# A change to a kernel

A Trainium2 kernel in raw Bass. Each change is traced through the code before it is run; then its result is given, and at the end why.

## The inputs

The reference program's inputs, by name, type and shape:

~~~text
x: float32 [6250, 256]
src: int32 [100000]
dst: int32 [100000]
edge_weight: float32 [100000]
L0_gnn_eps: float32 [1]
L0_gnn_W1: float32 [256, 256]
L0_gnn_b1: float32 [256]
L0_gnn_g1: float32 [256]
L0_gnn_be1: float32 [256]
L0_gnn_W2: float32 [256, 256]
L0_gnn_b2: float32 [256]
L0_gnn_g2: float32 [256]
L0_gnn_be2: float32 [256]
L0_ffn_Wr: float32 [256, 8]
L0_ffn_br: float32 [8]
L0_ffn_ln_g: float32 [8, 256]
L0_ffn_ln_b: float32 [8, 256]
L0_ffn_W1: float32 [8, 256, 1024]
L0_ffn_b1: float32 [8, 1024]
L0_ffn_W2: float32 [8, 1024, 256]
L0_ffn_b2: float32 [8, 256]
L1_gnn_c1_w1: float32 [256, 256]
L1_gnn_c1_b1: float32 [256]
L1_gnn_c1_w2: float32 [256, 256]
L1_gnn_c1_b2: float32 [256]
L1_gnn_c1_g: float32 [256]
L1_gnn_c1_b: float32 [256]
L1_gnn_bn1_g: float32 [256]
L1_gnn_bn1_b: float32 [256]
L1_gnn_c2_w1: float32 [256, 256]
L1_gnn_c2_b1: float32 [256]
L1_gnn_c2_w2: float32 [256, 256]
L1_gnn_c2_b2: float32 [256]
L1_gnn_c2_g: float32 [256]
L1_gnn_c2_b: float32 [256]
L1_gnn_bn2_g: float32 [256]
L1_gnn_bn2_b: float32 [256]
L1_ffn_sW1: float32 [256, 256]
L1_ffn_sb1: float32 [256]
L1_ffn_sW2: float32 [256, 128]
L1_ffn_sb2: float32 [128]
L1_ffn_sW3: float32 [128, 256]
L1_ffn_sb3: float32 [256]
L1_ffn_eW1: float32 [4, 256, 128]
L1_ffn_eb1: float32 [4, 128]
L1_ffn_eW2: float32 [4, 128, 64]
L1_ffn_eb2: float32 [4, 64]
L1_ffn_eW3: float32 [4, 64, 256]
L1_ffn_eb3: float32 [4, 256]
L1_ffn_gW: float32 [256, 4]
L1_ffn_gb: float32 [4]
~~~

## The kernel

This version passes the check below. Parts that the changes do not touch are left out, as marked.

~~~python
from contextlib import ExitStack
import numpy as np
import concourse.bass as bass
from concourse import mybir
F32 = mybir.dt.float32
I32 = mybir.dt.int32
I16 = mybir.dt.int16
BF16 = mybir.dt.bfloat16
ALU = mybir.AluOpType
ACT = mybir.ActivationFunctionType
AX = mybir.AxisListType
P = 128
N = 6250
D = 256
KD = D // P
NB = 50
FULL = N // P
REST = N - FULL * P
BLK = 2 * P
NJ = NB // 2
LAST = N - (NJ - 1) * BLK
EDGES = 100000
SRC, DST, WEIGHT = range(3)
EPT = 784
G = 4
# ... lines 26 to 28 left out
RING = 7
# ... lines 30 to 32 left out
COPIES = 3
# ... lines 34 to 45 left out
COLS = SPARE // P
# ... lines 47 to 50 left out
def take(eng, sem, n=1):
    eng.wait_ge(sem, n)
    eng.sem_inc(sem, -n)
def chain(eng, ins, sem):
    ins.then_inc(sem, 1)
    take(eng, sem)
# ... lines 57 to 61 left out
        def sb(what, shape, dt=F32):
            return ctx.enter_context(nc.sbuf_tensor(f"{tag}_{what}", shape, dt))
        def sem(what):
            used.append(nc.alloc_semaphore(f"{tag}_{what}"))
            return used[-1]
# ... lines 67 to 72 left out
def carve(area, start, shape):
    size = int(np.prod(shape))
    v = area[:, start:start + size]
    if len(shape) == 2:
        v = v.rearrange("p (a b) -> p a b", b=shape[1])
    if len(shape) == 3:
        v = v.rearrange("p (a b c) -> p a b c", b=shape[1], c=shape[2])
    return v
# ... lines 81 to 85 left out
        af = flat(c.A)
# ... lines 87 to 91 left out
        at = 3 * size + ZERO
# ... lines 93 to 100 left out
        pads, consts, spare_made, floats, made, v = (sem(n) for n in ("pads", "consts", "spare_made", "floats", "made", "v"))
        list_turned, list_copied, edges_asked = sem("list_turned"), sem("list_copied"), sem("edges_asked")
# ... lines 103 to 229 left out
def scattered_sum(nc, c, a):
# ... lines 231 to 233 left out
    def run(block, sb, sem):
        tf = flat(c.T)
        msg = carve(tf, 0, (LR * G, D))
        at = MSG + LR * GE // 2
# ... lines 238 to 249 left out
        v, small = sem("v"), sem("small")
# ... lines 251 to 408 left out
        def _(dve):
# ... lines 410 to 423 left out
            def pick(g, s, key):
                take(dve, pick_free[s])
                for j in range(G):
                    ins = ts(picks[s][:, j, :], c.iota[:], key(j), c.edges[:, WEIGHT, bass.ds(g * G + j, 1)], ALU.is_equal, ALU.mult)
# ... lines 428 to 489 left out
def finish_stats(dve, act_go, act_done, c, v, at=slice(0, NB)):
    begin_stats(dve, act_go, c, v, at)
    finish_roots(dve, act_done, c, v, at)
def norm_block(act, c, out, j):
    for q in range(2):
        t = j * 2 + q
        ins = act.activation(out[:, q, :], tile_at(c.X, t), ACT.Identity,
# ... lines 497 to 504 left out
def segment_sum(nc, c, edges, take_from, add_to, ranges, next_slot, next_w):
    def run(block, sb, sem):
# ... lines 507 to 533 left out
        def _(act):
# ... lines 535 to 538 left out
            def scale(q, h):
                act.wait_ge(landed[h], q * (16 * G) + 16 * G)
                for j in range(G):
                    m = msg[:, h * G + j, :]
                    ins = act.activation(m, m, ACT.Identity, scale=edge[:, h, WEIGHT, j:j + 1])
# ... lines 544 to 573 left out
        def _(dve):
            def matrices(h, skip, s):
                cols = c.iota[:][:, None, :].to_broadcast([P, G, P])
                keys = edge[:, h, add_to, :][:, :, None].to_broadcast([P, G, P])
                if skip is None:
                    ins = dve.tensor_tensor(hot[:, s], cols, keys, ALU.is_equal)
                else:
                    ins = dve.scalar_tensor_tensor(hot[:, s], cols, c.first[:, bass.ds(skip, 1)], keys, ALU.add, ALU.is_equal)
# ... lines 582 to 595 left out
            with dve.Fori(0, NG // RING) as q:
                last = None
                for h in range(RING):
# ... lines 599 to 602 left out
                    last = (h, *node_tiles(mybir.EngineType.DVE, q * RING + h))
                finish(*last)
    stage(nc, run, "segment_sum")
def blocks(eng, body):
# ... lines 607 to 630 left out
def pair(sem, name):
    return [sem(f"{name}{s}") for s in range(2)]
def cols_block(c, j):
    return c.T[:, :, bass.ds(j * BLK, BLK)]
def pcols(c, name, n=KD, skip=0):
    at = c.pat[name][0] + skip
    return c.pcol[:, at:at + n]
def turn_to_cols(pe, c, row, turn):
    for s in range(2):
        for k in range(KD):
            mm = pe.transpose(turn[:, k * BLK + s * P:k * BLK + (s + 1) * P], row[:, s, k * P:(k + 1) * P], c.ident[:])
    return mm
def store_cols(act, c, j, src, bias):
    for m in range(KD):
        ins = act.activation(c.T[:, m, bass.ds(j * BLK, BLK)], src[:, m * BLK:(m + 1) * BLK], ACT.Identity,
                             bias=bias[:, m:m + 1])
    return ins
def apply_affine(act, c, out, src, func):
    for m in range(KD):
        ins = act.activation(out[:, m, :], src[:, m, :], func, bias=c.affine[:, 1, m:m + 1], scale=c.affine[:, 0, m:m + 1])
# ... lines 651 to 657 left out
def stats_blocks(dve, c, stats, stored):
    def one(j, n):
        take(dve, stored)
        for m in range(KD):
            ins = dve.bn_stats(stats[:, m, bass.ds(j, 1), :].rearrange("p a s -> p (a s)"), c.T[:, m, bass.ds(j * BLK, n)])
# ... lines 663 to 676 left out
def summed_product(nc, c, w, w_ready, bias, gamma, beta):
    CH = 2
    NC = -(-NJ // CH)
    RC = 4 if COPIES == 3 else 3
    def run(block, sb, sem):
        row = [sb(f"row{s}", [P, 2, D]) for s in range(2)]
        stats, agg = sb("stats", [P, KD, NJ, 6]), sb("agg", [P, KD, 2])
        grown = sb("grown", [P, NB])
        part = [carve(flat(c.A), r * COPIES * CH * BLK * KD, (COPIES, CH * BLK * KD)) for r in range(RC)]
        turn, out = c.ps[0:2], c.ps[2:4]
# ... lines 687 to 706 left out
        def _(act):
            def copy(j):
                s = j % 2
                take(act, turned[s])
                act.sem_inc(row_free[s], 1)
                if j % CH == CH - 1:
                    act.sem_inc(part_free[j // CH % RC], 1)
                act.copy(cols_block(c, j), turn[s][:].rearrange("p (k n) -> p k n", k=KD)).then_inc(in_t, 1)
# ... lines 715 to 727 left out
        def _(pe):
            def turn_sum(j):
                s, last = j % 2, part_of(j)[:, COPIES - 1, :]
# ... lines 731 to 809 left out
def norm_product(nc, c, w, w_ready, bias, gamma, beta):
    def run(block, sb, sem):
# ... lines 812 to 814 left out
        normed, prod, out_free = sem("normed"), pair(sem, "prod"), pair(sem, "out_free")
# ... lines 816 to 830 left out
        def _(dve):
            stat = stats_blocks(dve, c, stats, stored)
            def store(j, s, n=BLK):
                take(dve, prod[s])
                for m in range(KD):
                    ins = dve.tensor_scalar(c.T[:, m, bass.ds(j * BLK, BLK)], out[s][:, m * BLK:(m + 1) * BLK],
# ... lines 837 to 867 left out
def norm_to_rows(nc, c, residual):
    def run(block, sb, sem):
        col = [sb(f"col{s}", [P, KD, BLK]) for s in range(2)]
        sum_ = [sb(f"sum{s}", [P, 2, D]) for s in range(2)]
        turn = c.ps[0:2]
# ... lines 873 to 916 left out
def message_rows(nc, c, w, w_ready, b_dram, from_x):
    def run(block, sb, sem):
        bias = sb("bias", [P, D])
        col = [sb(f"col{s}", [P, KD, BLK]) for s in range(2)]
        row = [sb(f"row{s}", [P, 2, D]) for s in range(2)]
        rows = c.A
        turn, out = c.ps[0:2], c.ps[2:4]
        w_in, v, go, done, kept, stored = (sem(n) for n in ("w_in", "v", "go", "done", "kept", "stored"))
        h_out, stats_ready, row_free = sem("h_out"), sem("stats_ready"), pair(sem, "row_free")
        row_ready, turned, col_ready, col_free = (pair(sem, n) for n in ("row_ready", "turned", "col_ready", "col_free"))
        prod, out_free, added = pair(sem, "prod"), pair(sem, "out_free"), sem("added")
        @block.sync
        def _(sp):
            sp.dma_start(bias[:], b_dram[None, :].to_broadcast([P, D])).then_inc(w_in, 16)
# ... lines 931 to 937 left out
        def _(act):
            if from_x:
                root(act, go, done, c.rstd)
                take(act, stats_ready)
                def norm(j, s):
                    take(act, row_free[s])
                    norm_block(act, c, row[s], j).then_inc(row_ready[s], 1)
            else:
                def norm(j, s):
                    take(act, col_free[s])
                    apply_affine(act, c, col[s], cols_block(c, j), ACT.Relu).then_inc(col_ready[s], 1)
# ... lines 949 to 954 left out
        def _(pe):
            def turn_rows(s):
                take(pe, row_ready[s])
                turn_to_cols(pe, c, row[s], turn[s]).then_inc(turned[s], 1)
# ... lines 959 to 972 left out
        def _(dve):
            def copy(s):
                take(dve, turned[s])
                take(dve, col_free[s])
                dve.sem_inc(row_free[s], 1)
                dve.tensor_copy(col[s][:], turn[s][:].rearrange("p (k n) -> p k n", k=KD)).then_inc(col_ready[s], 1)
# ... lines 979 to 1003 left out
def router(nc, c, a, wr_name, br_name, ne, moe):
    HB, HR = 5, 3
    XC = 10
    def run(block, sb, sem):
        wr, br = sb("wr", [P, KD, ne]), sb("br", [P, ne])
        row = [sb(f"row{s}", [P, 2, D]) for s in range(2)]
# ... lines 1010 to 1012 left out
        logit, prob, eid, cand, pick1, pick2 = (carve(work, i * n3, (NB, ne)) for i in range(6))
        small = [carve(work, 6 * n3 + i * NB, (NB,)) for i in range(12)]
        top, total, p1, p2, first, q1, q2 = small[:7]
        tot, cum, cum2, pos = (carve(work, 3600 + i * n3, (NB, ne)) for i in range(4))
        turn, lg = c.ps[0:2], c.ps[2:4]
        w_in, v, go, done, mlp_in = (sem(n) for n in ("w_in", "v", "go", "done", "mlp_in"))
        row_ready, turned, col_ready, col_free, lg_ready = (pair(sem, n) for n in ("row_ready", "turned", "col_ready", "col_free", "lg_ready"))
        iota_done, exp_go, exp_done, kept = (sem(n) for n in ("iota_done", "exp_go", "exp_done", "kept"))
        rank_go, rank_done = sem("rank_go"), sem("rank_done")
        in_t, stats_ready, row_free = sem("in_t"), sem("stats_ready"), pair(sem, "row_free")
# ... lines 1023 to 1028 left out
        slots = sb("slots", [P, COLS]) if moe else None
# ... lines 1030 to 1034 left out
        scale2_ready, x_ready, x_out = sem("scale2_ready"), sem("x_ready"), sem("x_out")
        end, endi = sb("end", [P, E8]), sb("endi", [P, E8], I32)
        base, end_last = sb("base", [P, E8]), sb("end_last", [P, 1])
# ... lines 1038 to 1040 left out
        def _(sp):
            sp.dma_start(wr[:], a[wr_name].rearrange("(k p) n -> p k n", p=P)).then_inc(w_in, 16)
            sp.dma_start(br[:], a[br_name][None, :].to_broadcast([P, ne])).then_inc(w_in, 16)
            sp.wait_ge(w_in, 32)
            if moe:
                tokens = c.xn_dram.rearrange("(p t) d -> p (t d)", t=NB)
                for q in range(NB // XC):
                    sp.wait_ge(x_ready, q + 1)
# ... lines 1049 to 1055 left out
            else:
                loads, _ = mlp_weights(c, a)
                for view, source in loads:
                    sp.dma_start(view, source).then_inc(mlp_in, 16)
                sp.wait_ge(mlp_in, 16 * len(loads))
# ... lines 1061 to 1075 left out
        def _(act):
# ... lines 1077 to 1080 left out
            def norm(j, s):
                take(act, row_free[s])
                norm_block(act, c, row[s], j).then_inc(row_ready[s], 1)
# ... lines 1084 to 1092 left out
            act.activation(prob, logit, ACT.Exp).then_inc(exp_done, 1)
            if moe:
                act.wait_ge(scale2_ready, 1)
                for t in range(NB):
                    ins = act.activation(c.A[:, t, :], c.X[:, t, :], ACT.Identity,
                                         bias=shift2[:, t:t + 1], scale=scale2[:, t:t + 1])
                    if t % XC == XC - 1:
                        ins.then_inc(x_ready, 1)
# ... lines 1101 to 1105 left out
        def _(pe):
            def turn_rows(s):
                take(pe, row_ready[s])
                turn_to_cols(pe, c, row[s], turn[s]).then_inc(turned[s], 1)
            def logits(j, s):
# ... lines 1111 to 1115 left out
                mm.then_inc(lg_ready[s], 1)
            pe.wait_ge(w_in, 32)
            ahead(pe, turn_rows, logits)
            if moe:
                take(pe, rank_go)
                pe.matmul(c.ps[4][:, 0:n3], c.upper[:], cand.rearrange("p t e -> p (t e)"), start=True, stop=True)
                pe.matmul(c.ps[5][:, 0:n3], c.ones[:], cand.rearrange("p t e -> p (t e)"), start=True, stop=True).then_inc(rank_done, 1)
# ... lines 1123 to 1131 left out
        def _(dve):
# ... lines 1133 to 1143 left out
            def copy(s):
                take(dve, turned[s])
                dve.sem_inc(row_free[s], 1)
                if not moe:
                    take(dve, col_free[s])
                chain(dve, dve.tensor_copy(col[s][:], turn[s][:].rearrange("p (k n) -> p k n", k=KD)), v)
                dve.sem_inc(col_ready[s], 1)
                if not moe:
                    dve.sem_inc(in_t, 1)
            def read(j, s):
                take(dve, lg_ready[s])
                for q in range(2):
                    tt(logit[:, bass.ds(j * 2 + q, 1), :].rearrange("p t e -> p (t e)"),
                       lg[s][:, q * ne:(q + 1) * ne], br[:], ALU.add).then_inc(v, 1)
# ... lines 1158 to 1168 left out
            tt(logit, logit, bcast(top, ne), ALU.subtract).then_inc(exp_go, 1)
# ... lines 1170 to 1204 left out
            tt(cand, pick1, pick2, ALU.add).then_inc(rank_go, 1)
# ... lines 1206 to 1209 left out
            step = 1
# ... lines 1211 to 1246 left out
            for q in range(n2 // HB):
# ... lines 1248 to 1251 left out
                for u in range(HB):
                    n = q * HB + u
                    ins = ts(hot_tile[r][:, u, :], tiles[:], both(column)[:, n:n + 1], both(value)[:, n:n + 1], ALU.is_equal, ALU.mult)
                ins.then_inc(hot_ready[r], 1)
# ... lines 1256 to 1263 left out
            ts(over[:], full[:], float(SPARE + TOKEN_ROWS), -float(TOKEN_ROWS), ALU.is_ge, ALU.mult).then_inc(v, 1)
# ... lines 1265 to 1269 left out
def expert_ffn(nc, c, a):
    SLOTS = SLOTS_FFN
    LOADS = 4 * 16
    last_step = lambda eng: eng.value_load(c.last_step[0:1, 0:1], min_val=STEPS_MIN - 1, max_val=MT // SLOTS - 1)
    def run(block, sb, sem):
        tf, af = flat(c.T), flat(c.A)
# ... lines 1276 to 1286 left out
        turn, ph, py = c.ps[0], c.ps[1:3], c.ps[3:5]
        slots = lambda name: [sem(f"{name}{s}") for s in range(SLOTS)]
# ... lines 1289 to 1294 left out
        def _(sp):
            def load(i, s):
# ... lines 1297 to 1301 left out
                sp.dma_start(b2[s], one(a["L0_ffn_b2"]).to_broadcast([P, D])).then_inc(slot_in[s], 16)
# ... lines 1303 to 1311 left out
        def _(pool):
# ... lines 1313 to 1324 left out
            last = last_step(pool)
# ... lines 1326 to 1333 left out
            for s in range(SLOTS):
                pool.wait_ge(y_out[s], last * 32 + 32)
# ... lines 1336 to 1346 left out
        def _(pe):
            def turn_x(q, s):
                pe.wait_ge(rows_in[s], q * 32 + 32)
                turn_to_cols(pe, c, xs[s], turn).then_inc(turned, 1)
# ... lines 1351 to 1371 left out
            last = last_step(pe)
# ... lines 1373 to 1378 left out
        def _(dve):
# ... lines 1380 to 1408 left out
            last = last_step(dve)
# ... lines 1410 to 1418 left out
def combine_message(nc, c, w, w_ready, b_dram):
    PARTS = ((0, 6), (6, 16), (16, 26), (26, 38), (38, 50))
    WIDE = 12
    def run(block, sb, sem):
        bias, one = sb("bias", [P, D]), sb("one", [P, P], BF16)
        pieces, left, third, part = sb("pieces", [P, 2, D], BF16), sb("left", [P, D]), sb("third", [P, D], BF16), sb("part", [P, D])
# ... lines 1425 to 1427 left out
        row = [sb(f"row{s}", [P, 2, D]) for s in range(2)]
        turn, out = c.ps[0:2], c.ps[2:4]
        b_in, v, go, done, stored, h_out = (sem(n) for n in ("b_in", "v", "go", "done", "stored", "h_out"))
        y_in, y_free, stats_ready = pair(sem, "y_in"), pair(sem, "y_free"), [sem(f"stats_ready{n}") for n in range(len(PARTS))]
        row_ready, turned, col_ready, row_free, col_free = (pair(sem, n) for n in ("row_ready", "turned", "col_ready", "row_free", "col_free"))
        prod, out_free, one_made = pair(sem, "prod"), pair(sem, "out_free"), sem("one_made")
        made = sem("made")
        @block.sync
        def _(sp):
# ... lines 1437 to 1443 left out
            sp.dma_start(bias[:], b_dram[None, :].to_broadcast([P, D])).then_inc(b_in, 16)
# ... lines 1445 to 1453 left out
        def _(pool):
            tt, ts = pool.tensor_tensor, pool.tensor_scalar
            for n in range(3):
                ts(mask[:, n:n + 1], c.node[:, 0:1], float(n * 32), None, ALU.is_equal).then_inc(made, 1)
            pool.memset(one[:], 1.0).then_inc(made, 1)
# ... lines 1459 to 1461 left out
            tt(left[:], bias[:], third[:], ALU.subtract).then_inc(made, 1)
            ts(part[:], third[:], mask[:, 0:1], None, ALU.mult).then_inc(made, 1)
            take(pool, made, 2)
            chain(pool, pool.tensor_copy(third[:], left[:]), made)
            tt(left[:], left[:], third[:], ALU.subtract).then_inc(made, 1)
            ts(bias[:], third[:], mask[:, 1:2], None, ALU.mult).then_inc(made, 1)
            take(pool, made, 2)
            tt(part[:], part[:], bias[:], ALU.add).then_inc(made, 1)
            ts(left[:], left[:], mask[:, 2:3], None, ALU.mult).then_inc(made, 1)
            take(pool, made, 2)
            chain(pool, tt(part[:], part[:], left[:], ALU.add), made)
            for q in range(2):
                pool.tensor_copy(pieces[:, q, :], part[:]).then_inc(one_made, 1)
        @block.scalar
        def _(act):
            def normed(j):
# ... lines 1478 to 1484 left out
                norm_block(act, c, row[s], j).then_inc(row_ready[s], 1)
            def turn_copy(j):
# ... lines 1487 to 1491 left out
                act.copy(col[s][:], turn[s][:].rearrange("p (k n) -> p k n", k=KD)).then_inc(col_ready[s], 1)
# ... lines 1493 to 1508 left out
        def _(pe):
            def turn_rows(j):
                s = j % 2
                take(pe, row_ready[s])
                turn_to_cols(pe, c, row[s], turn[s]).then_inc(turned[s], 1)
# ... lines 1514 to 1532 left out
        def _(dve):
# ... lines 1534 to 1537 left out
            for n, (lo, hi) in enumerate(PARTS):
                r = n % 2
                take(dve, y_in[r], 32)
                for k in range(2):
                    for t in range(lo, hi):
                        ins = dve.scalar_tensor_tensor(c.X[:, t, :], y[r][:, k, (t - lo) * D:(t - lo + 1) * D], c.pick[:, t, k:k + 1],
                                                       c.X[:, t, :], ALU.mult, ALU.add)
                    chain(dve, ins, v)
# ... lines 1546 to 1552 left out
                begin_stats(dve, go, c, v, slice(lo, hi))
                if n == 0 or n == len(PARTS) - 1:
                    close(n)
    stage(nc, run, "combine_message")
SH2, EN, EH1, EH2 = 128, 4, 128, 64
EP = EN // 2
def mlp_weights(c, a):
    af = flat(c.A)
# ... lines 1561 to 1612 stand in the diff
        def _(sp):
            sp.dma_start(wr[:], a["L1_ffn_gW"].rearrange("(k p) n -> p k n", p=P)).then_inc(w_in, 16)
# ... lines 1615 to 1620 stand in the diff
                             c.X[:, j * 2:j * 2 + 2, :]).then_inc(written, 16)
            sp.wait_ge(stored, NJ)
            sp.dma_start(out_dram[FULL * P:N, :], c.X[0:REST, FULL, :]).then_inc(written, 16)
            sp.wait_ge(written, 16 * NJ)
            sp.wait_ge(w_in, 32)
            sp.wait_ge(mlp_in, 16 * len(loads))
        @block.gpsimd
# ... lines 1628 to 1643 stand in the diff
                        t = b * 2 + q
# ... lines 1645 to 1650 stand in the diff
                if b is None:
                    return
                s = b % 2
                if b >= 2:
                    take(act, sum_free[s])
                norm_block(act, c, sum_[s], b).then_inc(residual_ready[s], 1)
                if b >= 2:
                    take(act, cols_free[s])
# ... lines 1659 to 1670 stand in the diff
            def first_exp(w):
                take(act, exp_go)
                act.activation(prob[:, 0:w, :], prob[:, 0:w, :], ACT.Exp).then_inc(exp_done, 1)
            def second_exp(w):
                take(act, exp_go)
                for q in small[5:7]:
                    act.activation(q[:, 0:w], q[:, 0:w], ACT.Exp).then_inc(exp_done, 1)
            def upper():
                take(act, up_ready)
                b, e = pcols(c, "L1_ffn_sb1"), pcols(c, "L1_ffn_eb1", EN)
                for m in range(KD):
                    act.activation(h1[:, m, :], up[0][:, m * BLK:(m + 1) * BLK], ACT.Relu, bias=b[:, m:m + 1])
                for i in range(EN):
                    ins = act.activation(e1[:, i, :], up[1 + i // 2][:, i % 2 * BLK:(i % 2 + 1) * BLK], ACT.Relu, bias=e[:, i:i + 1])
                ins.then_inc(up_done, 1)
            def lower():
                take(act, low_ready)
                b, e = pcols(c, "L1_ffn_sb2", 1), pcols(c, "L1_ffn_eb2", EP)
# ... lines 1689 to 1710 stand in the diff
                    i = j - lo
                    adds, steps = tail_slot(p, i)
                    ahead_adds, _ = tail_slot(p, i + 1) if j + 1 < hi else tail_slot(p + 1, 0)
                    topping = i == hi - lo - 1 and p < last
                    w = 2 * (TAIL_PARTS[p + 1][1] - TAIL_PARTS[p + 1][0]) if p < last else 0
                    lower()
                    if topping:
                        if p + 2 <= last:
                            part_root(p + 2)
                        first_exp(w)
                    step(*steps("A"))
                    rows_ahead(adds("D"))
                    if j + 1 < NJ:
                        upper()
                    if topping:
# ... lines 1726 to 1735 stand in the diff
                if b is None:
                    return
                s = b % 2
                take(pe, cols_ready[s])
                take(pe, six_free)
                for q in range(2):
                    for k in range(KD):
                        mm = pe.transpose(six[:, q * D + k * P:q * D + (k + 1) * P], col[s][:, k, q * P:(q + 1) * P], c.ident[:])
                mm.then_inc(turned, 1)
# ... lines 1745 to 1762 stand in the diff
                for m in range(KD):
                    for k in range(KD):
                        pe.matmul(up[0][:, m * BLK:(m + 1) * BLK], sw1[:, k, m * P:(m + 1) * P], x[:, k, :],
                                  start=(k == 0), stop=(k == KD - 1))
            def upper_experts(j):
                x = cols_block(c, j)
                for i in range(EN):
                    for k in range(KD):
# ... lines 1771 to 1803 stand in the diff
                    mm.then_inc(res_ready, 1)
# ... lines 1805 to 1825 stand in the diff
                        upper_experts(j + 1)
                    step(*steps("B"))
                    third(0)
                    step(*steps("E"))
# ... lines 1830 to 1836 stand in the diff
        @block.vector
        def _(dve):
            tt = dve.tensor_tensor
            top, total, p1, p2, first, q1, q2 = small
            def rows_added(b):
                if b is None:
                    return
                s, x = b % 2, c.X[:, b * 2:b * 2 + 2, :]
                take(dve, residual_ready[s])
                take(dve, turned)
                dve.sem_inc(cols_free[s], 1)
                chain(dve, tt(sum_[s][:], sum_[s][:], six[:].rearrange("p (t d) -> p t d", t=2), ALU.add), v_dve)
                dve.sem_inc(six_free, 1)
                chain(dve, dve.scalar_tensor_tensor(x, sum_[s][:], 0.0, x, ALU.max, ALU.add), v_dve)
                dve.sem_inc(sum_free[s], 1)
                for q in range(2):
                    stat_tile(dve, c, b * 2 + q)
# ... lines 1854 to 1860 stand in the diff
                lo, hi = TAIL_PARTS[p]
                dve.drain().then_inc(v_dve, 1)
                take(dve, v_dve)
                begin_stats(dve, go, c, v_dve, slice(lo * 2, hi * 2))
            def roots(p):
                lo, hi = TAIL_PARTS[p]
                finish_roots(dve, done, c, v_dve, slice(lo * 2, hi * 2))
                dve.sem_inc(normed, 1)
            def maxima(p):
                lo, hi = TAIL_PARTS[p]
                w = 2 * (hi - lo)
                here = logit[:, lo * 2:hi * 2, :]
                chain(dve, dve.tensor_reduce(top[:, 0:w], here, AX.X, ALU.max), v_dve)
                tt(prob[:, 0:w, :], here, bcast(top[:, 0:w], ne), ALU.subtract).then_inc(exp_go, 1)
            def choices(p):
                w = 2 * (TAIL_PARTS[p][1] - TAIL_PARTS[p][0])
# ... lines 1877 to 1890 left out
                tt(q1[:, 0:w], p1[:, 0:w], p1[:, 0:w], ALU.subtract).then_inc(v_dve, 1)
                tt(q2[:, 0:w], p2[:, 0:w], p1[:, 0:w], ALU.subtract).then_inc(v_dve, 1)
                take(dve, v_dve, 2)
                dve.sem_inc(exp_go, 1)
            def gates(p):
                lo, hi = TAIL_PARTS[p]
# ... lines 1897 to 1899 left out
                chain(dve, tt(t, q1[:, 0:w], q2[:, 0:w], ALU.add), v_dve)
                chain(dve, dve.reciprocal(t, t), v_dve)
                for pick, q in ((pick1, q1), (pick2, q2)):
                    chain(dve, tt(q[:, 0:w], q[:, 0:w], t, ALU.mult), v_dve)
                    chain(dve, tt(pick[:, 0:w, :], pick[:, 0:w, :], bcast(q[:, 0:w], ne), ALU.mult), v_dve)
                chain(dve, tt(c.gate[:, lo * 2:hi * 2, 0:ne], pick1[:, 0:w, :], pick2[:, 0:w, :], ALU.add), v_dve)
                dve.sem_inc(gated, 1)
            def gate_hidden():
                take(dve, low_done)
                take(dve, wide_ready)
                e = e2.rearrange("p u n -> p (u n)")
# ... lines 1911 to 1934 stand in the diff
                for j in range(lo, hi):
                    i = j - lo
# ... lines 1937 to 1946 stand in the diff
                    result(j)
                    step(*steps("C"))
                    rows_added(adds("D"))
                    step(*steps("D"))
                    if i == hi - lo - 2 and p < last:
                        maxima(p + 1)
                        if p + 2 <= last:
                            sums(p + 2)
    stage(nc, run, "last_rows_and_mlp")
def build(nc, a, out_dram):
    c = Chip()
    c.pat = {}
    at = 0
# ... lines 1960 to 1967 left out
    for name, at, rows in (("L0_ffn_ln_g", P, KD * E8), ("L0_ffn_ln_b", P + KD * E8, KD * E8),
                           ("L0_ffn_b1", P + 2 * KD * E8, KH * E8)):
# ... lines 1970 to 1977 left out
    with ExitStack() as ctx:
        def sb(name, shape, dt=F32):
            return ctx.enter_context(nc.sbuf_tensor(name, shape, dt))
        c.X, c.A = sb("X", [P, NB, D]), sb("A", [P, NB, D])
# ... lines 1982 to 1984 left out
        c.ident, c.upper, c.ones = (sb(n, [P, P]) for n in ("ident", "upper", "ones"))
# ... lines 1986 to 1996 left out
        c.gate, c.pick = sb("gate", [P, NB, 5]), sb("pick", [P, NB, 2])
# ... lines 1998 to 2001 left out
        c.ps = [ctx.enter_context(nc.psum_tensor(f"bank{i}", [P, 512], F32)) for i in range(8)]
# ... lines 2003 to 2032 left out
~~~

## The check

Each version is built for the chip and then run in the instruction-level simulator with its race detector on. The run must end, and the outputs must be finite and agree with the reference within bounds. A version can fail by a data race, a semaphore race, a deadlock, NaN or inf, wrong values, a read of memory that it has not written, or a refusal by the build. The simulator fills memory that was never written with NaN and refuses most reads of bytes that still belong to an earlier tile.

## Change 1, to the kernel above

~~~diff
--- before.py
+++ after.py
@@ -1561,52 +1561,56 @@
     sw1, sw2, sw3 = carve(af, 0, (KD, D)), carve(af, 512, (KD, SH2)), carve(af, 768, (D,))
     ew1 = carve(af, 1024, (EN, KD, EH1))
     ew2, ew3 = carve(af, 2048, (EN, EH2)), carve(af, 2304, (EP, D))
-    b3 = carve(af, 2816, (D,))[0:EN + 1]
     loads = [(sw1, a["L1_ffn_sW1"].rearrange("(k p) n -> p k n", p=P)),
              (sw2, a["L1_ffn_sW2"].rearrange("(k p) n -> p k n", p=P)),
              (sw3, a["L1_ffn_sW3"]),
-             (ew2, a["L1_ffn_eW2"].rearrange("e h g -> h e g")),
-             (b3[0:EN], a["L1_ffn_eb3"]), (b3[EN:EN + 1], a["L1_ffn_sb3"][None, :])]
+             (ew2, a["L1_ffn_eW2"].rearrange("e h g -> h e g"))]
     loads += [(ew3[:, u], a["L1_ffn_eW3"][2 * u:2 * u + 2].rearrange("v g o -> (v g) o")) for u in range(EP)]
     loads += [(ew1[:, e], a["L1_ffn_eW1"][e].rearrange("(k p) h -> p k h", p=P)) for e in range(EN)]
-    return loads, (sw1, sw2, sw3, ew1, ew2, ew3, b3)
-TAIL_PARTS = ((0, 4), (4, 8), (8, 12), (12, 16), (16, 20), (20, NJ))
+    return loads, (sw1, sw2, sw3, ew1, ew2, ew3)
+TAIL_PARTS = ((0, 4), (4, 9), (9, 15), (15, 23), (23, NJ))
 POINTS = ("A", "B", "E", "C", "D")
 def tail_slot(p, i):
     blocks_of = lambda n: range(*TAIL_PARTS[n]) if n < len(TAIL_PARTS) else range(0)
-    adds = dict(zip([(u, at) for u in range(3) for at in "AD"], blocks_of(p + 2)))
-    steps = dict(zip([(u, at) for u in range(3) for at in POINTS],
+    slots = range(len(blocks_of(p)) - 1)
+    adds = dict(zip([(u, at) for u in slots for at in "AD"], blocks_of(p + 2)))
+    steps = dict(zip([(u, at) for u in slots for at in POINTS],
                      [(kind, b) for b in blocks_of(p + 1) for kind in ("turn", "logits", "list")]))
     return (lambda at: adds.get((i, at))), (lambda at: steps.get((i, at), ("", 0)))
 def last_rows_and_mlp(nc, c, a, out_dram):
-    ne, W = EN, 2 * (NJ - TAIL_PARTS[-1][0])
+    ne, W = EN, 2 * max(hi - lo for lo, hi in TAIL_PARTS)
     def run(block, sb, sem):
         af = flat(c.A)
-        loads, (sw1, sw2, sw3, ew1, ew2, ew3, b3) = mlp_weights(c, a)
-        gate_col = carve(af, 3328, (BLK,))[0:EN + 1]
-        spread = carve(af, 3584, (EP, P))[0:EN + 1]
-        lists = carve(af, 3840, (BLK,))[0:ne]
+        loads, (sw1, sw2, sw3, ew1, ew2, ew3) = mlp_weights(c, a)
+        bias3 = [carve(af, 2816 + e * D, (D,)) for e in range(EN + 1)]
+        lists = [sb(f"lists{s}", [ne, BLK])[:] for s in range(2)]
         h1, e1 = carve(af, 4096, (KD, BLK)), carve(af, 4608, (EN, BLK))
         h2, e2 = carve(af, 5632, (BLK,)), carve(af, 6144, (EP, BLK))
         sum_ = [carve(af, 7424 + s * 2 * D, (2, D)) for s in range(2)]
         row = [carve(af, 8448 + s * 2 * D, (2, D)) for s in range(2)]
         col = [carve(af, 9472 + s * KD * BLK, (KD, BLK)) for s in range(2)]
         logit = carve(af, 10496, (NB, ne))
-        prob, cand, pick1, pick2, eid = (carve(af, 10700 + i * W * ne, (W, ne)) for i in range(5))
-        small = [carve(af, 11000 + i * W, (W,)) for i in range(7)]
+        prob, cand, pick1, pick2, eid = (carve(af, 6656 + i * W * ne, (W, ne)) for i in range(5))
+        small = [carve(af, 7000 + i * W, (W,)) for i in range(7)]
         wr, br = sb("wr", [P, KD, ne]), sb("br", [P, ne])
         up, low, wide, six, seven = c.ps[0:3], c.ps[3:5], c.ps[5], c.ps[6], c.ps[7]
-        lg, turned_list = seven[0:ne, 0:BLK], seven[:, BLK:BLK + 2 * ne]
+        head = TAIL_PARTS[0][1]
+        turn_at = lambda b: up[2] if b < head and b % 2 else seven
+        lg_at = lambda b: (up[0] if b < head else seven)[0:ne, 0:BLK]
+        list_at = lambda b: (up[1] if b < head else seven)[:, BLK:BLK + 2 * ne]
         w_in, mlp_in, v, v_dve, made = (sem(n) for n in ("w_in", "mlp_in", "v", "v_dve", "made"))
         residual_ready, sum_free, cols_ready, cols_free = (pair(sem, n) for n in ("residual_ready", "sum_free", "cols_ready", "cols_free"))
         turned, six_free, res_ready = sem("turned"), sem("six_free"), sem("res_ready")
         go, done, normed = sem("go"), sem("done"), sem("normed")
         row_ready, row_free = pair(sem, "row_ready"), pair(sem, "row_free")
-        back, x_ready, lg_ready, list_ready, list_turned, list_read = (
-            sem(n) for n in ("back", "x_ready", "lg_ready", "list_ready", "list_turned", "list_read"))
+        back, x_ready = pair(sem, "back"), pair(sem, "x_ready")
+        lg_ready, list_ready, list_turned, list_read = (sem(n) for n in ("lg_ready", "list_ready", "list_turned", "list_read"))
+        bias_in, bias_made, pv = sem("bias_in"), sem("bias_made"), sem("pv")
         exp_go, exp_done, gated = sem("exp_go"), sem("exp_done"), sem("gated")
         up_ready, up_done, low_ready, low_done = (sem(n) for n in ("up_ready", "up_done", "low_ready", "low_done"))
-        gate_turned, gate_copied, wide_ready, e2_ready = (sem(n) for n in ("gate_turned", "gate_copied", "wide_ready", "e2_ready"))
+        gate_rows = carve(af, 12224, (2, EP * P))
+        gate_spread = sem("gate_spread")
+        wide_ready, e2_ready = sem("wide_ready"), sem("e2_ready")
         stored, written = sem("stored"), sem("written")
         last = len(TAIL_PARTS) - 1
         @block.sync
@@ -1615,6 +1619,9 @@
             sp.dma_start(br[:], a["L1_ffn_gb"][None, :].to_broadcast([P, ne])).then_inc(w_in, 16)
             for view, source in loads:
                 sp.dma_start(view, source).then_inc(mlp_in, 16)
+            for e in range(EN):
+                sp.dma_start(bias3[e], a["L1_ffn_eb3"][e:e + 1, :].to_broadcast([P, D])).then_inc(bias_in, 16)
+            sp.dma_start(bias3[EN], a["L1_ffn_sb3"][None, :].to_broadcast([P, D])).then_inc(bias_in, 16)
             for j in range(NJ - 1):
                 sp.wait_ge(stored, j + 1)
                 sp.dma_start(out_dram[j * BLK:(j + 1) * BLK, :].rearrange("(t p) d -> p t d", p=P),
@@ -1628,16 +1635,11 @@
         def _(pool):
             pool.iota(eid, pattern=[[0, W], [1, ne]], base=0, channel_multiplier=0,
                       allow_small_or_imprecise_dtypes=True).then_inc(made, 1)
-            pool.memset(spread, 1.0).then_inc(v, 1)
-            pool.wait_ge(v, 1)
-            pool.affine_select(out=spread, in_=spread, compare_op=ALU.is_ge, fill=0.0,
-                               base=0, pattern=[[P, EP], [1, P]], channel_multiplier=-EH2).then_inc(v, 1)
-            pool.wait_ge(v, 2)
-            pool.affine_select(out=spread, in_=spread, compare_op=ALU.is_ge, fill=0.0,
-                               base=EH2 - 1, pattern=[[-P, EP], [-1, P]], channel_multiplier=EH2).then_inc(made, 1)
-            for p, (lo, hi) in enumerate(TAIL_PARTS):
-                pool.wait_ge(normed, p + 1)
-                for b in range(lo, hi):
+            def normalise(blocks):
+                for b in blocks:
+                    for n, (lo, hi) in enumerate(TAIL_PARTS):
+                        if lo == b:
+                            pool.wait_ge(normed, n + 1)
                     if b >= 2:
                         take(pool, row_free[b % 2])
                     for q in range(2):
@@ -1645,6 +1647,21 @@
                         ins = pool.tensor_scalar(row[b % 2][:, q, :], c.X[:, t, :], c.rstd[:, t:t + 1], c.shift[:, t:t + 1],
                                                  ALU.mult, ALU.add)
                     ins.then_inc(row_ready[b % 2], 1)
+            def turns_in(p, i):
+                if p > last:
+                    return []
+                steps = tail_slot(p, i)[1]
+                return [steps(at)[1] for at in POINTS if steps(at)[0] == "turn"]
+            normalise(range(*TAIL_PARTS[0]))
+            pool.wait_ge(bias_in, 16 * (EN + 1))
+            for e in range(EN):
+                pool.tensor_tensor(bias3[e], bias3[e], bias3[EN], ALU.add).then_inc(pv, 1)
+            take(pool, pv, EN)
+            pool.sem_inc(bias_made, 1)
+            normalise(turns_in(0, 0))
+            for p, (lo, hi) in enumerate(TAIL_PARTS):
+                for j in range(lo, hi):
+                    normalise(turns_in(p, j - lo + 1) if j + 1 < hi else turns_in(p + 1, 0))
         @block.scalar
         def _(act):
             def rows_ahead(b):
@@ -1659,12 +1676,12 @@
                 apply_affine(act, c, col[s], cols_block(c, b), ACT.Identity).then_inc(cols_ready[s], 1)
             def step(kind, b):
                 if kind == "turn":
-                    take(act, back)
+                    take(act, back[b % 2])
                     act.sem_inc(row_free[b % 2], 1)
-                    act.copy(cols_block(c, b), seven[:].rearrange("p (k n) -> p k n", k=KD)).then_inc(x_ready, 1)
+                    act.copy(cols_block(c, b), turn_at(b)[:].rearrange("p (k n) -> p k n", k=KD)).then_inc(x_ready[b % 2], 1)
                 if kind == "logits":
                     take(act, lg_ready)
-                    act.copy(lists, lg).then_inc(list_ready, 1)
+                    act.copy(lists[b % 2], lg_at(b)).then_inc(list_ready, 1)
             def part_root(p):
                 lo, hi = TAIL_PARTS[p]
                 root(act, go, done, c.rstd[:, lo * 2:hi * 2])
@@ -1689,22 +1706,29 @@
                 for u in range(EP):
                     act.activation(e2[:, u, :], low[1][:, u * BLK:(u + 1) * BLK], ACT.Relu, bias=e[:, u:u + 1])
                 act.activation(h2, low[0][:, 0:BLK], ACT.Relu, bias=b).then_inc(low_done, 1)
-            def gate_to_col():
-                take(act, gate_turned)
-                act.copy(gate_col, low[0][0:EN + 1, BLK:2 * BLK]).then_inc(gate_copied, 1)
+            def spread_gates(j):
+                for n, (lo, hi) in enumerate(TAIL_PARTS):
+                    if lo == j:
+                        act.wait_ge(gated, n + 1)
+                act.copy(gate_rows.rearrange("p q (e h) -> p q e h", h=EH2),
+                         c.gate[:, j * 2:j * 2 + 2, 0:ne][:, :, :, None].to_broadcast([P, 2, ne, EH2])).then_inc(gate_spread, 1)
             w0 = 2 * (TAIL_PARTS[0][1] - TAIL_PARTS[0][0])
             for b in range(*TAIL_PARTS[0]):
                 rows_ahead(b)
             part_root(0)
-            for b0, b1 in zip(range(*TAIL_PARTS[0]), range(*TAIL_PARTS[1])):
-                rows_ahead(b1)
-                step("turn", b0)
-                step("logits", b0)
+            step("turn", 0)
+            for b in range(1, head + 1):
+                rows_ahead(TAIL_PARTS[1][0] + b - 1)
+                if b < head:
+                    step("turn", b)
+                step("logits", b - 1)
             first_exp(w0)
             upper()
             second_exp(w0)
+            for b in range(TAIL_PARTS[1][0] + head, TAIL_PARTS[1][1]):
+                rows_ahead(b)
             part_root(1)
-            gate_to_col()
+            spread_gates(0)
             rows_ahead(tail_slot(0, 0)[0]("A"))
             for p, (lo, hi) in enumerate(TAIL_PARTS):
                 for j in range(lo, hi):
@@ -1726,10 +1750,10 @@
                         second_exp(w)
                     for at in "BEC":
                         step(*steps(at))
-                    if j + 1 < NJ:
-                        gate_to_col()
                     rows_ahead(ahead_adds("A"))
                     step(*steps("D"))
+                    if j + 1 < NJ:
+                        spread_gates(j + 1)
         @block.tensor
         def _(pe):
             def rows_back(b):
@@ -1745,18 +1769,20 @@
             def step(kind, b):
                 if kind == "turn":
                     take(pe, row_ready[b % 2])
-                    if b > 0:
+                    if b > head:
                         take(pe, list_read)
-                    turn_to_cols(pe, c, row[b % 2], seven).then_inc(back, 1)
+                    turn_to_cols(pe, c, row[b % 2], turn_at(b)).then_inc(back[b % 2], 1)
                 if kind == "logits":
-                    take(pe, x_ready)
+                    take(pe, x_ready[b % 2])
                     for k in range(KD):
-                        mm = pe.matmul(lg, wr[:, k, :], cols_block(c, b)[:, k, :], start=(k == 0), stop=(k == KD - 1))
+                        mm = pe.matmul(lg_at(b), wr[:, k, :], cols_block(c, b)[:, k, :], start=(k == 0), stop=(k == KD - 1))
                     mm.then_inc(lg_ready, 1)
                 if kind == "list":
                     take(pe, list_ready)
+                    if 0 < b < head:
+                        take(pe, list_read)
                     for q in range(2):
-                        mm = pe.transpose(turned_list[:, q * ne:(q + 1) * ne], lists[:, q * P:(q + 1) * P], c.ident[0:ne, 0:ne])
+                        mm = pe.transpose(list_at(b)[:, q * ne:(q + 1) * ne], lists[b % 2][:, q * P:(q + 1) * P], c.ident[0:ne, 0:ne])
                     mm.then_inc(list_turned, 1)
             def upper_shared(j):
                 x = cols_block(c, j)
@@ -1771,33 +1797,28 @@
                         mm = pe.matmul(up[1 + i // 2][:, i % 2 * BLK:(i % 2 + 1) * BLK], ew1[:, i, k, :], x[:, k, :],
                                        start=(k == 0), stop=(k == KD - 1))
                 mm.then_inc(up_ready, 1)
-            def gates_turned(j):
-                for n, (lo, hi) in enumerate(TAIL_PARTS):
-                    if lo == j:
-                        pe.wait_ge(gated, n + 1)
-                for q in range(2):
-                    mm = pe.transpose(low[0][0:EN + 1, BLK + q * P:BLK + (q + 1) * P], c.gate[:, j * 2 + q, :], c.ident[:])
-                mm.then_inc(gate_turned, 1)
+            def gates_wide():
+                take(pe, gate_spread)
+                for u in range(EP):
+                    for q in range(2):
+                        mm = pe.transpose(wide[:, u * BLK + q * P:u * BLK + (q + 1) * P],
+                                          gate_rows[:, q, u * P:(u + 1) * P], c.ident[:])
+                mm.then_inc(wide_ready, 1)
             def lower():
                 take(pe, up_done)
                 for i in range(EN):
                     half = i % 2 * EH2
                     pe.matmul(low[1][half:half + EH2, i // 2 * BLK:(i // 2 + 1) * BLK], ew2[:, i, :], e1[:, i, :],
                               start=True, stop=True)
-                take(pe, gate_copied)
                 for k in range(KD):
                     mm = pe.matmul(low[0][:, 0:BLK], sw2[:, k, :], h1[:, k, :], start=(k == 0), stop=(k == KD - 1))
                 mm.then_inc(low_ready, 1)
-                for u in range(EP):
-                    mm = pe.matmul(wide[:, u * BLK:(u + 1) * BLK], spread[:, u, :], gate_col, start=True, stop=True)
-                mm.then_inc(wide_ready, 1)
             def third(q):
                 if q == 0:
                     take(pe, six_free)
                     take(pe, e2_ready)
                 at, out = slice(q * P, (q + 1) * P), six[:, q * D:(q + 1) * D]
                 pe.matmul(out, h2[:, at], sw3, start=True, stop=False)
-                pe.matmul(out, gate_col[:, at], b3, start=False, stop=False)
                 for u in range(EP):
                     mm = pe.matmul(out, e2[:, u, at], ew3[:, u, :], start=False, stop=(u == EP - 1))
                 if q == 1:
@@ -1805,21 +1826,26 @@
             pe.wait_ge(w_in, 32)
             for b in range(*TAIL_PARTS[0]):
                 rows_back(b)
-            for b0, b1 in zip(range(*TAIL_PARTS[0]), range(*TAIL_PARTS[1])):
-                rows_back(b1)
-                for kind in ("turn", "logits", "list"):
-                    step(kind, b0)
+            step("turn", 0)
+            for b in range(1, head + 1):
+                rows_back(TAIL_PARTS[1][0] + b - 1)
+                if b < head:
+                    step("turn", b)
+                step("logits", b - 1)
+                step("list", b - 1)
             pe.wait_ge(mlp_in, 16 * len(loads))
-            pe.wait_ge(made, 2)
+            take(pe, list_read)
             upper_shared(0)
             upper_experts(0)
-            gates_turned(0)
+            for b in range(TAIL_PARTS[1][0] + head, TAIL_PARTS[1][1]):
+                rows_back(b)
             lower()
             for p, (lo, hi) in enumerate(TAIL_PARTS):
                 for j in range(lo, hi):
                     adds, steps = tail_slot(p, j - lo)
                     if j + 1 < NJ:
                         upper_shared(j + 1)
+                    gates_wide()
                     rows_back(adds("A"))
                     step(*steps("A"))
                     if j + 1 < NJ:
@@ -1830,7 +1856,6 @@
                     third(1)
                     step(*steps("C"))
                     if j + 1 < NJ:
-                        gates_turned(j + 1)
                         lower()
                     rows_back(adds("D"))
                     step(*steps("D"))
@@ -1854,7 +1879,7 @@
             def step(kind, b):
                 if kind == "list":
                     take(dve, list_turned)
-                    chain(dve, tt(logit[:, b * 2:b * 2 + 2, :], turned_list.rearrange("p (t e) -> p t e", e=ne),
+                    chain(dve, tt(logit[:, b * 2:b * 2 + 2, :], list_at(b).rearrange("p (t e) -> p t e", e=ne),
                                   br[:][:, None, :].to_broadcast([P, 2, ne]), ALU.add), v_dve)
                     dve.sem_inc(list_read, 1)
             def sums(p):
@@ -1911,24 +1936,32 @@
                 tt(e, e, wide[:], ALU.mult).then_inc(e2_ready, 1)
             def result(j):
                 x = c.X[:, j * 2:j * 2 + 2, :]
+                if j == 0:
+                    dve.wait_ge(bias_made, 1)
+                for e in range(ne):
+                    for q in range(2):
+                        dve.scalar_tensor_tensor(x[:, q, :], bias3[e], c.gate[:, j * 2 + q, e:e + 1], x[:, q, :],
+                                                 ALU.mult, ALU.add).then_inc(v_dve, 1)
+                    take(dve, v_dve, 2)
                 take(dve, res_ready)
                 chain(dve, tt(x, x, six[:].rearrange("p (t d) -> p t d", t=2), ALU.add), v_dve)
                 dve.sem_inc(six_free, 1)
                 dve.sem_inc(stored, 1)
-            chain(dve, dve.memset(c.gate[:, :, ne:ne + 1], 1.0), v_dve)
             dve.sem_inc(six_free, 1)
             dve.wait_ge(w_in, 32)
-            dve.wait_ge(made, 2)
+            dve.wait_ge(made, 1)
             for b in range(*TAIL_PARTS[0]):
                 rows_added(b)
             sums(0)
             roots(0)
-            for b0, b1 in zip(range(*TAIL_PARTS[0]), range(*TAIL_PARTS[1])):
-                rows_added(b1)
-                step("list", b0)
+            for b in range(1, head + 1):
+                rows_added(TAIL_PARTS[1][0] + b - 1)
+                step("list", b - 1)
             maxima(0)
             choices(0)
             gates(0)
+            for b in range(TAIL_PARTS[1][0] + head, TAIL_PARTS[1][1]):
+                rows_added(b)
             sums(1)
             roots(1)
             for p, (lo, hi) in enumerate(TAIL_PARTS):
@@ -1937,10 +1970,10 @@
                     adds, steps = tail_slot(p, i)
                     gate_hidden()
                     if i == hi - lo - 1 and p < last:
+                        if p + 2 <= last:
+                            roots(p + 2)
                         choices(p + 1)
                         gates(p + 1)
-                        if p + 2 <= last:
-                            roots(p + 2)
                     rows_added(adds("A"))
                     for at in "ABE":
                         step(*steps(at))
~~~

### Trace

1. Hunks in order.
   - `mlp_weights` drops `b3` from `loads` and from the returned tuple.
   - `TAIL_PARTS` becomes sizes 4, 5, 6, 8, 2, and `tail_slot` uses `len - 1` slots.
   - `W` becomes 16. `bias3` (5×256 from 2816), `lists` (two `sb` tensors), `prob`.. (6656), `small` (7000) and `gate_rows` (12224) take new places.
   - For b < 4, turns use `seven`/`up[2]`, logits `up[0]`, lists `up[1]`.
   - `back` and `x_ready` become pairs; `bias_in`, `bias_made`, `pv`, `gate_spread` are new.
   - Sync loads the biases. Pool drops `spread`, sums the biases and normalises by `turns_in`.
   - ACT `spread_gates` replaces `gate_to_col`. PE `gates_wide` replaces the spread matmul, and `third` loses its bias matmul.
   - DVE `result` adds the biases, `made` is awaited at 1, and `roots(p + 2)` moves before `choices`.

2. Layout of A in floats: `ew3` 2304–2816; `bias3` 2816–4096, where `h1` starts; `e2` 6144–6656; five 64-wide arrays 6656–6976; seven 16-wide 7000–7112; `sum_` from 7424; `row` 8448–9472; `col` to 10496; `logit` to 10696; `gate_rows` 12224–12736. A holds 50·256 = 12800. Nothing overlaps. The largest part has w = 16, so `prob[:, 0:w, :]` fits, and the iota covers all 16 columns. `lists` grows SBUF by 2 KiB; the total cannot be formed from the printed lines.

3. Does `tail_slot` place everything? `zip` truncates silently.
   - p=0: 3 slots give 15 points for 5·3 = 15 steps, and 6 add places for 6 blocks.
   - p=1: 20 points for 18 steps, 8 places for 8 blocks.
   - p=2: 25 points for 24 steps, 10 places for 2 blocks.
   - p=3: 35 points for 6 steps.

   Everything fits. The last step of p=0 is `("list", 8)` at (2,"D"), and `maxima(1)` stands after `step(*steps("D"))` at i = 2, so the logits are complete. `sums(2)` follows the adds of 9..14, also in slots 0..2.

4. Head on banks. PE: turn 0 into `seven`; `rows_back(4)`; turn 1 into `up[2]`; logits 0 after `x_ready[0]`; list 0 after `list_ready`. Then turn 2 rewrites `seven`: ACT's read of block 0 finished before the `x_ready[0]` already taken. Logits 1 rewrites `up[0]`: ACT's read gave the `list_ready` taken in list 0. List 1 rewrites `up[1]`: `if 0 < b < head: take(pe, list_read)`. Turn 3 rewrites `up[2]` after `x_ready[1]` of block 1. After list 3, `take(pe, list_read)` collects the fourth count before `upper_shared(0)`. The takes are lists 1, 2, 3 and this one, against four increments.

5. Block 4 skips `list_read` (`if b > head`). Is `seven` free? Its last user is turn 2, read before `x_ready[0]` was taken. Block 5 takes list 4's count, and so on; only block 24's count is left over. `lists[b % 2]`: ACT rewrites `lists[0]` for block 2 after `lg_ready` of block 2, issued on PE after list 0. The Trainium skill's TensorE page states matmuls complete in program order, so that read has ended.

6. Does the head deadlock? ACT: rows 0..3, root 0, turn 0, rows 4, turn 1, logits 0, ..., rows 7, logits 3, `first_exp`, `upper`, `second_exp`, rows 8, root 1, `spread_gates(0)`, rows 9. PE: ..., `upper_experts(0)`, `rows_back(8)`, `lower`. DVE: lists 0..3, maxima, choices, gates, rows 8, `sums(1)`, `roots(1)`. `rows_back(8)` needs ACT's rows 8, behind `second_exp`, which needs `choices(0)` and the exponentials; `upper` needs only `up_ready`, issued by PE before. No cycle.

7. Pool order. `turns_in(0,0)` = [4, 5], `turns_in(0,1)` = [6, 7], `turns_in(0,2)` = [8], `turns_in(0,3)` = []; at j = 3 comes `turns_in(1,0)`. Blocks run in sequence, with `normed` awaited at 0, 4, 9, 15, 23. `normed` reaches 2 before DVE's loop and 3 at p=0, i=3, before the slots that turn block 9. The bias sum stands after blocks 0..3 and before block 4, and needs only DMAs, so it cannot hold up `result(0)` for ever.

8. `gate_rows` has one copy. ACT writes j+1 at the end of slot j; PE reads j in `gates_wide`. ACT passes `upper()` in slot j, whose `up_ready` comes from `upper_experts(j + 1)`, issued after `gates_wide` in the same slot. In-order completion closes this. In the other direction `take(pe, gate_spread)` closes it. Shape: (e h) = 4·64 = 256 = EP·P; the transpose of columns u·128.. puts experts 2u and 2u+1 on partition halves, as `low[1]` does with `half`. `wide` is rewritten in slot j+1 only after `third(0)` of slot j took `e2_ready`, which follows DVE's read.

9. `wide_ready` now comes after `upper_shared(j + 1)`, not from `lower`. DVE's `gate_hidden` waits for it first in the slot; PE needs only `gate_spread`, issued by ACT at the end of the previous slot. For j = lo that waits on `gated`, incremented by `gates(p + 1)` in slot hi−1. That needs `exp_done`; ACT's `second_exp` follows `upper`, which needs PE's experts, and the top slot has no steps or adds. `roots(p + 2)` first on DVE needs `done` from `part_root(p + 2)`, right after ACT's `lower()`. No cycle.

10. Middle slot, p=0, j=1: list 5 at A, turn 6 at B. PE's turn waits for `list_read`; DVE reaches list 5 after `gate_hidden` and `rows_added`, both fed by earlier PE work. List 6 at C, turn 7 at D: DVE's C follows `result`, fed by `third(1)`; PE's `rows_back(D)` gets `six_free` from `result`, then its D gets the count. ACT's `rows_ahead` before D needs frees from this slot's `rows_added(A)`. All move.

11. `result`: in0 `bias3[e]`, scalar `c.gate[.., e:e+1]`, in1 and out X, all SBUF from partition 0, legal. Two instructions touch different q, and `take(dve, v_dve, 2)` separates the experts. Only DVE increments `v_dve`. Pool's and ACT's reads of that X block ended before its list reached DVE. Values: the gates are q1, q2 times the reciprocal of their sum, so they add to 1, and Σ g(b3 + sb3) equals the old row-of-ones form. `bias_made` follows `take(pool, pv, EN)`, and `pv` follows all 80 counts of `bias_in`.

12. Removed items: the memset of gate column 4 has no reader here, since all printed reads in this stage take `0:ne`. PE's `made` wait went with `spread`; `dve.wait_ge(made, 1)` matches the one increment. `third` still opens with `start=True` and closes with `stop=(u == EP - 1)`. The router's `loads, _` unpacking still works. The final DMA tail and unpopulated rows keep their former extent.

13. Weighing: no fault followed. The riskiest new access is the single `gate_rows` buffer rewritten by ACT, closed by `take(act, up_ready)` inside `upper()`; next is `up[1]`, closed by `take(pe, list_read)`. The unprinted lines of the choices and the space total leave a small doubt. The forecast is that this version will pass.

Verdict before the run: it passes the check (chance of passing: 85 in 100).

### Result

The version passed the check. It also gave the right result on a Trainium2 chip.

## Why change 1 passed

A near version deadlocked:

~~~text
DeadlockException: Deadlock detected!
simulate(): machine quiescent with 6 timeline(s) still parked — deadlock:
  Core 0: DVE waits for PL, PL waits for ACT, ACT waits for PE, PE waits for DVE.
  The program has branches, so an instruction said to be still to come may never run.
  Core 0: DVE is stuck at I-16422 (TensorTensor, kernel.py:1949): last_rows_and_mlp13124_biased (Sem148) is 0 and must be >= 1. PL I-13262 (TensorTensor, kernel.py:1658) would add 1, but comes 18 instructions after I-13239, where PL is stuck; 24 more instructions would add to it.
[cut]
~~~

From that version to this one (the hunks that bear on the fault; 3 others are left out):

~~~diff
--- before.py
+++ after.py
@@ -1607,5 +1606,5 @@
         back, x_ready = pair(sem, "back"), pair(sem, "x_ready")
         lg_ready, list_ready, list_turned, list_read = (sem(n) for n in ("lg_ready", "list_ready", "list_turned", "list_read"))
-        bias_in, biased, pv = sem("bias_in"), sem("biased"), sem("pv")
+        bias_in, bias_made, pv = sem("bias_in"), sem("bias_made"), sem("pv")
         exp_go, exp_done, gated = sem("exp_go"), sem("exp_done"), sem("gated")
         up_ready, up_done, low_ready, low_done = (sem(n) for n in ("up_ready", "up_done", "low_ready", "low_done"))
@@ -1647,28 +1648,19 @@
                                                  ALU.mult, ALU.add)
                     ins.then_inc(row_ready[b % 2], 1)
-            def add_bias(p):
-                pool.wait_ge(gated, p + 1)
-                for b in range(*TAIL_PARTS[p]):
-                    for e in range(ne):
-                        for q in range(2):
-                            t = b * 2 + q
-                            pool.tensor_scalar(part[e % 2][:, q, :], bias3[e], c.gate[:, t, e:e + 1], None, ALU.mult).then_inc(pv, 1)
-                        take(pool, pv, 2 if e == 0 else 3)
-                        x = c.X[:, b * 2:b * 2 + 2, :]
-                        ins = pool.tensor_tensor(x, x, part[e % 2], ALU.add)
-                        if e < ne - 1:
-                            ins.then_inc(pv, 1)
-                    ins.then_inc(biased, 1)
-            normalise(0)
+            def turns_in(p, i):
+                if p > last:
+                    return []
+                steps = tail_slot(p, i)[1]
+                return [steps(at)[1] for at in POINTS if steps(at)[0] == "turn"]
+            normalise(range(*TAIL_PARTS[0]))
             pool.wait_ge(bias_in, 16 * (EN + 1))
             for e in range(EN):
                 pool.tensor_tensor(bias3[e], bias3[e], bias3[EN], ALU.add).then_inc(pv, 1)
             take(pool, pv, EN)
-            normalise(1)
-            add_bias(0)
-            for p in range(1, len(TAIL_PARTS)):
-                if p + 1 <= last:
-                    normalise(p + 1)
-                add_bias(p)
+            pool.sem_inc(bias_made, 1)
+            normalise(turns_in(0, 0))
+            for p, (lo, hi) in enumerate(TAIL_PARTS):
+                for j in range(lo, hi):
+                    normalise(turns_in(p, j - lo + 1) if j + 1 < hi else turns_in(p + 1, 0))
         @block.scalar
         def _(act):
@@ -1945,6 +1937,12 @@
             def result(j):
                 x = c.X[:, j * 2:j * 2 + 2, :]
+                if j == 0:
+                    dve.wait_ge(bias_made, 1)
+                for e in range(ne):
+                    for q in range(2):
+                        dve.scalar_tensor_tensor(x[:, q, :], bias3[e], c.gate[:, j * 2 + q, e:e + 1], x[:, q, :],
+                                                 ALU.mult, ALU.add).then_inc(v_dve, 1)
+                    take(dve, v_dve, 2)
                 take(dve, res_ready)
-                dve.wait_ge(biased, j + 1)
                 chain(dve, tt(x, x, six[:].rearrange("p (t d) -> p t d", t=2), ALU.add), v_dve)
                 dve.sem_inc(six_free, 1)
~~~

The easiest place to break is `result(0)`, where DVE needs a value made on Pool while Pool itself needs ACT's turns. In this version DVE's only wait on Pool there is `dve.wait_ge(bias_made, 1)`. Pool gives it after `normalise(range(*TAIL_PARTS[0]))` and the bias sum, before block 4. Blocks 2 and 3 take `row_free` from the head's turns 0 and 1, and the sum waits for `bias_in`. None of that needs `result`. DVE then adds the biases itself.

In the near version `result` waited for `biased`, which `add_bias(0)` gave only after `normalise(1)`, blocks 4 to 8. Block 8 needs `row_free[0]` from turn 6, which stands in slot 1 at "B". PE reaches slot 1 only past `rows_back(adds("D"))` of slot 0, whose `six_free` comes from `result(0)`.

The message prints that ring: DVE waits for PL, PL for ACT, ACT for PE, PE for DVE, with `biased` at 0 and needing 1. That Pool is parked at block 8 and PE at `six_free` is likely; the printed part of the message names neither.

The rule comes from the code: an in-order stream cannot reach an increment that stands behind a wait which needs that increment's consumer. The chip result was given for this version; no chip run of the near one is shown.

The trace in hindsight. Step 7 decided it: the bias sum stands "before block 4", so `bias_made` cannot wait on a tail slot. It left a gap: it did not follow the `row_free` takes of blocks 2 and 3, which the head's turns 0 and 1 meet. Step 13 ranked `gate_rows` and `up[1]` as riskiest, while the near run failed at the DVE–Pool wait in `result`. Recounts agree: 15, 18, 24 and 6 steps; 80 `bias_in` counts; 25 `list_read` increments against 24 takes. Two of the points that rested on left-out lines are the SBUF total in step 2 and gates summing to 1 in step 11, where `t` is printed as the sum of `q1` and `q2` but the lines that make `pick1` and `pick2` are left out. The passing build and right values settle both for this run.

To carry over. When work between two loops is moved to another engine, list what that engine must pass before its first increment, and check that none of it needs a later slot of the waiting loop.
